# A change to a kernel

A Trainium2 kernel in Tile for eight cores. Each change is traced through the code before it is run; then its result is given, and at the end why.

## The inputs

From the reference program:

~~~python
kernel_name = 'mk_cond_resid_d2_seqx_r4_e79b26'
~~~

The reference program's inputs, by name, type and shape, before any split over the cores:

~~~text
x: bfloat16 [2, 1024, 256]
cond_1024: bfloat16 [2, 256]
L0_cond_W_in: bfloat16 [256, 256]
L0_cond_b_in: bfloat16 [256]
L0_cond_Wih0: bfloat16 [768, 256]
L0_cond_Whh0: bfloat16 [768, 256]
L0_cond_bih0: bfloat16 [768]
L0_cond_bhh0: bfloat16 [768]
L0_cond_Wih1: bfloat16 [768, 256]
L0_cond_Whh1: bfloat16 [768, 256]
L0_cond_bih1: bfloat16 [768]
L0_cond_bhh1: bfloat16 [768]
L0_cond_W_out: bfloat16 [256, 256]
L0_cond_b_out: bfloat16 [256]
L0_cond_W_gate: bfloat16 [256, 256]
L0_cond_b_gate: bfloat16 [256]
L1_cond_router_W: bfloat16 [512, 8]
L1_cond_router_bias: bfloat16 [8]
L1_cond_w1: bfloat16 [256, 512]
L1_cond_w3: bfloat16 [256, 512]
L1_cond_w2: bfloat16 [512, 256]
L1_cond_W1e: bfloat16 [8, 256, 256]
L1_cond_W2e: bfloat16 [8, 256, 256]
~~~

## The kernel

This version passes the check below.

~~~python
import contextlib
import ml_dtypes
import numpy as np
import concourse.bass as bass
import concourse.tile as tile
from concourse import mybir
from concourse.masks import make_identity
BF = mybir.dt.bfloat16
F32 = mybir.dt.float32
ACT = mybir.ActivationFunctionType
ALU = mybir.AluOpType
AX = mybir.AxisListType
W = 32
OWN = 256
N = W + OWN
NB = 4
CB = N // NB
K1 = 5
K2 = 5
TOL = 2.0 ** -6
def input_shard_spec():
    return {}
def kernel(tc, ins, outs):
    nc = tc.nc
    pid = nc.partition_id()
    x = ins["x"].rearrange("b t c -> (b t) c")
    cond = ins["cond_1024"]
    out = outs[0].rearrange("b t c -> (b t) c")
    p0 = lambda k: ins["L0_cond_" + k]
    p1 = lambda k: ins["L1_cond_" + k]
    mask = np.zeros((8, 128), np.float32)
    mask[0::4] = 30000.0
    maskt = nc.inline_tensor(mask.astype(ml_dtypes.bfloat16), name="first_mask")
    sb = np.zeros((17, 2, 6, CB), np.float32)
    for i in range(2):
        sb[i, :, i] = sb[6 + i, :, i] = 1.0
        sb[2 + i, :, 2 + i] = sb[8 + i, :, 2 + i] = 1.0
        sb[4 + i, :, 4 + i] = 1.0
        sb[12, 0, 2 + i, :W] = 1.0
    selbt = nc.inline_tensor(sb.astype(ml_dtypes.bfloat16), name="bias_rows")
    sm_ = np.zeros((17, 2, N), np.float32)
    for i in range(2):
        sm_[13 + i, i] = sm_[15 + i, i] = 1.0
    selmt = nc.inline_tensor(sm_.astype(ml_dtypes.bfloat16), name="mix_rows")
    with contextlib.ExitStack() as st:
        cp = st.enter_context(tc.tile_pool(name="const", bufs=1))
        wk = st.enter_context(tc.tile_pool(name="work", bufs=2))
        gp = st.enter_context(tc.tile_pool(name="psum", bufs=1, space=bass.MemoryType.PSUM))
        def bank(name, shape, dt=F32, tag="m", bufs=2):
            return gp.tile(shape, dt, name=name, tag=tag, bufs=bufs)
        warm = cp.tile([128, 512], BF, name="warm")
        nc.vector.memset(warm[:], 0.0)
        ident = cp.tile([128, 128], BF, name="ident")
        nc.vector.memset(ident[:], 0.0)
        make_identity(nc, ident[:], nomemset=True)
        nc.scalar.preload_act_table(ACT.Sigmoid)
        def raw(name, n_o):
            return cp.tile([128, n_o, 256], BF, name=name)
        def load(eng, t, ap):
            eng.dma_start(out=t, in_=ap.rearrange("(o p) c -> p o c", p=128))
        win_r, wo_r, wg_r = raw("win_r", 2), raw("wo_r", 2), raw("wg_r", 2)
        wih_r = [[raw("wih0a", 3), raw("wih0b", 3)], [raw("wih1a", 3), raw("wih1b", 3)]]
        whh_r = [[raw("whh0a", 3), raw("whh0b", 3)], [raw("whh1a", 3), raw("whh1b", 3)]]
        x_tok = raw("x_tok", 2)
        x_hal = cp.tile([W, 256], BF, name="x_hal")
        vec = [cp.tile([17, 128], BF, name=f"vec{l}") for l in range(2)]
        selb = cp.tile([17, 2, 6, CB], BF, name="selb")
        selm = cp.tile([17, 2, N], BF, name="selm")
        ctxb = cp.tile([128, 256], BF, name="ctxb")
        rb = cp.tile([128, 8], BF, name="rb")
        rw = cp.tile([128, 4, 8], BF, name="rw")
        w1 = cp.tile([128, 2, 512], BF, name="w1")
        w3 = cp.tile([128, 2, 512], BF, name="w3")
        w2 = cp.tile([128, 4, 256], BF, name="w2")
        w1e = cp.tile([128, 16, 256], BF, name="w1e")
        w2e = cp.tile([128, 16, 256], BF, name="w2e")
        def vload(eng, dst, ap):
            eng.dma_start(out=dst, in_=ap.rearrange("(r c) -> r c", c=128))
        bat = pid // 4
        load(nc.scalar, win_r[:], p0("W_in"))
        load(nc.scalar, wih_r[0][0][:], p0("Wih0")[0:384, :])
        nc.sync.dma_start(out=x_tok[:], in_=x[bass.ds(pid * OWN, OWN), :].rearrange("(o p) c -> p o c", p=128))
        hoff = ((pid + 7) % 8) * OWN + (OWN - W)
        nc.sync.dma_start(out=x_hal[:], in_=x[bass.ds(hoff, W), :])
        nc.scalar.dma_start(out=selm[:], in_=selmt[:, :, :])
        vload(nc.gpsimd, vec[0][13:15, :], p0("b_in"))
        vload(nc.gpsimd, vec[0][0:6, :], p0("bih0"))
        vload(nc.gpsimd, vec[0][6:12, :], p0("bhh0"))
        nc.sync.dma_start(out=vec[0][15:17, :], in_=cond[bass.ds(bat, 1), :].rearrange("a (r c) -> (a r) c", c=128))
        nc.sync.dma_start(out=vec[0][12:13, :], in_=maskt[bass.ds(pid, 1), :])
        load(nc.sync, wih_r[0][1][:], p0("Wih0")[384:768, :])
        nc.scalar.dma_start(out=selb[:], in_=selbt[:, :, :, :])
        load(nc.sync, whh_r[0][0][:], p0("Whh0")[0:384, :])
        load(nc.sync, whh_r[0][1][:], p0("Whh0")[384:768, :])
        vload(nc.gpsimd, vec[1][0:6, :], p0("bih1"))
        vload(nc.gpsimd, vec[1][6:12, :], p0("bhh1"))
        vload(nc.gpsimd, vec[1][13:15, :], p0("b_gate"))
        vload(nc.gpsimd, vec[1][15:17, :], p0("b_out"))
        nc.sync.dma_start(out=vec[1][12:13, :], in_=maskt[bass.ds(pid, 1), :])
        for i in range(2):
            load(nc.sync, wih_r[1][i][:], p0("Wih1")[i * 384:(i + 1) * 384, :])
            load(nc.sync, whh_r[1][i][:], p0("Whh1")[i * 384:(i + 1) * 384, :])
        nc.sync.dma_start(out=ctxb[:], in_=cond[bass.ds(bat, 1), :].broadcast_to([128, 256]))
        load(nc.sync, wg_r[:], p0("W_gate"))
        load(nc.sync, wo_r[:], p0("W_out"))
        nc.gpsimd.dma_start(out=rb[:], in_=p1("router_bias").rearrange("(a c) -> a c", a=1).broadcast_to([128, 8]))
        nc.gpsimd.dma_start(out=rw[:], in_=p1("router_W").rearrange("(k p) e -> p k e", p=128))
        load(nc.sync, w1[:], p1("w1"))
        load(nc.sync, w3[:], p1("w3"))
        load(nc.sync, w2[:], p1("w2"))
        nc.sync.dma_start(out=w1e[:], in_=p1("W1e").rearrange("e (k p) c -> p (e k) c", p=128))
        nc.sync.dma_start(out=w2e[:], in_=p1("W2e").rearrange("e (k p) c -> p (e k) c", p=128))
        for i in range(8):
            pw = bank("pw", [128, 512])
            nc.tensor.matmul(pw[:], lhsT=warm[:, 0:128], rhs=warm[:], start=True, stop=True)
        cpy = {"act": nc.scalar.copy, "dve": nc.vector.tensor_copy}
        def transpose_w(name, parts, engs, tags=("m", "m")):
            m = parts[0].shape[1]
            t = cp.tile([128, 2, len(parts) * m * 128], BF, name=name)
            for i, r in enumerate(parts):
                pt = bank("pt", [128, 2, m, 128], BF, tag=tags[i], bufs=2 if tags[i] == "m" else 1)
                for k in range(2):
                    for q in range(m):
                        nc.tensor.transpose(pt[:, k, q, :], r[:, q, k * 128:(k + 1) * 128], ident[:])
                cpy[engs[i]](out=t[:, :, i * m * 128:(i + 1) * m * 128], in_=pt[:].rearrange("p k q c -> p k (q c)"))
            return t
        winT = transpose_w("winT", [win_r], ("act",))
        xT = cp.tile([128, 2, N], BF, name="xT")
        for k in range(2):
            pt = bank("ptx", [128, N], BF, tag=f"pa{k}", bufs=1)
            for a in range(2):
                nc.tensor.transpose(pt[:, W + a * 128:W + (a + 1) * 128], x_tok[:, a, k * 128:(k + 1) * 128], ident[:])
            nc.tensor.transpose(pt[:, 0:W], x_hal[:, k * 128:(k + 1) * 128], ident[0:W, 0:W])
            cpy[("dve", "act")[k]](out=xT[:, k, :], in_=pt[:])
        mix = cp.tile([128, 2, N], BF, name="mix")
        for o in range(2):
            pm = bank("pm", [128, N], tag=f"pb{o}", bufs=1)
            for k in range(2):
                nc.tensor.matmul(pm[:], lhsT=winT[:, k, o * 128:(o + 1) * 128], rhs=xT[:, k, :], start=(k == 0), stop=False)
            nc.tensor.matmul(pm[:], lhsT=vec[0][:], rhs=selm[:, o, :], start=False, stop=True)
            nc.scalar.activation(out=mix[:, o, :], in_=pm[:], func=ACT.Tanh)
        XG = [cp.tile([128, 8, N], BF, name=f"xg{l}") for l in range(2)]
        wihT = [transpose_w("wih0T", wih_r[0], ("dve", "act")), None]
        whhT = [None, None]
        cols = cp.tile([128, 2, 17], F32, name="cols")
        def columns(l):
            pv = bank("pv", [128, 18], BF)
            nc.tensor.transpose(pv[:, 0:17], vec[l][:], ident[0:17, 0:17])
            nc.scalar.copy(out=cols[:, l], in_=pv[:, 0:17])
            for o in range(2):
                nc.vector.tensor_scalar(out=XG[l][:, 2 + o, :], in0=warm[:, 0:N], scalar1=cols[:, l, 10 + o:11 + o], scalar2=None, op0=ALU.add)
        HB = [[cp.tile([128, 2, CB + 2], BF, name=f"hb{l}{j}") for j in range(NB)] for l in range(2)]
        ZB = [cp.tile([128, 2, CB + 2], BF, name=f"zb{j}") for j in range(NB)]
        BB = [cp.tile([128, 2, CB + 2], BF, name=f"bb{j}") for j in range(NB)]
        for j in range(NB):
            nc.gpsimd.memset(ZB[j][:, :, 0:2], 0.0)
            nc.gpsimd.memset(BB[j][:, :, 0:2], 0.0)
        blk = lambda j: slice(j * CB, (j + 1) * CB)
        flat = lambda t: t[:].rearrange("p c t -> p (c t)")
        HL = [[cp.tile([128, 2, CB + 2], BF, name=f"hl{l}{j}") for j in range(NB)] for l in range(2)]
        diff = [cp.tile([128, NB, 2, CB], BF, name=f"diff{l}") for l in range(2)]
        chk = cp.tile([128, 10], F32, name="chk")
        steps = [(l, it, j) for l, K in ((0, K1), (1, K2)) for it in range(K) for j in range(NB)]
        live = {}
        def put(s):
            if s >= len(steps):
                return
            l, it, j = steps[s]
            pa = bank(f"pa{j}", [128, 4, CB], tag=f"pa{s % 3}", bufs=1)
            pb = bank(f"pb{j}", [128, 4, CB], tag=f"pb{s % 3}", bufs=1)
            if it == 0:
                v = 0 if j == 0 else 1
                nc.tensor.matmul(pa[:, 0:2], lhsT=vec[l][:], rhs=selb[:, v, 0:2], start=True, stop=False, skip_group_check=True)
                nc.tensor.matmul(pb[:], lhsT=vec[l][:], rhs=selb[:, v, 2:6], start=True, stop=False, skip_group_check=True)
            else:
                nc.tensor.matmul(pa[:], lhsT=ident[:], rhs=XG[l][:, 0:4, blk(j)], start=True, stop=False, skip_group_check=True)
                nc.tensor.matmul(pb[:], lhsT=ident[:], rhs=XG[l][:, 4:8, blk(j)], start=True, stop=False, skip_group_check=True)
            live[s] = dict(pa=pa, pb=pb)
        def project(s):
            l, it, j = steps[s]
            pa, pb = live[s]["pa"], live[s]["pb"]
            for o in (0, 1, 4, 5, 2, 3) if it else range(6):
                dst = pa[:, o] if o < 2 else pa[:, o - 2] if it and o >= 4 else pb[:, o - 2]
                for k in range(2):
                    if it:
                        w, h = whhT[l], HB[l][j][:, k, 1:CB + 1]
                    else:
                        w, h = wihT[l], (HL[0][j][:, k, 2:] if l else mix[:, k, blk(j)])
                    nc.tensor.matmul(dst, lhsT=w[:, k, o * 128:(o + 1) * 128], rhs=h, start=False, stop=(k == 1), skip_group_check=True)
        def reset(s):
            l, it, j = steps[s]
            d = live[s]
            d["r"] = wk.tile([128, 2, CB], BF, name=f"r{j}")
            nc.scalar.activation(out=d["r"][:], in_=d["pa"][:, 0:2], func=ACT.Sigmoid)
        def update(s):
            l, it, j = steps[s]
            d = live[s]
            nc.scalar.activation(out=ZB[j][:, :, 2:], in_=d["pb"][:, 0:2], func=ACT.Sigmoid)
            d["zc"] = wk.tile([128, 2, CB], BF, name=f"zc{j}")
            nc.gpsimd.tensor_scalar(out=d["zc"][:], in0=ZB[j][:, :, 2:], scalar1=-1.0, scalar2=1.0, op0=ALU.mult, op1=ALU.add)
            if it == 0:
                nc.scalar.copy(out=XG[l][:, 4:8, blk(j)], in_=d["pb"][:])
        def times(s):
            l, it, j = steps[s]
            d = live[s]
            d["t"] = wk.tile([128, 2, CB], BF, name=f"t{j}")
            nc.vector.tensor_mul(out=d["t"][:], in0=d["pa"][:, 2:4] if it else XG[l][:, 2:4, blk(j)], in1=d["r"][:])
            if it == 0:
                nc.vector.tensor_copy(out=XG[l][:, 0:2, blk(j)], in_=d["pa"][:, 0:2])
        def join(s):
            d = live[s]
            nc.tensor.matmul(d["pb"][:, 2:4], lhsT=ident[:], rhs=d["t"][:], start=False, stop=True, skip_group_check=True)
        def candidate(s):
            j = steps[s][2]
            d = live[s]
            d["n"] = wk.tile([128, 2, CB], BF, name=f"n{j}")
            nc.scalar.activation(out=d["n"][:], in_=d["pb"][:, 2:4], func=ACT.Tanh)
        def blend(s):
            j = steps[s][2]
            d = live[s]
            nc.vector.tensor_mul(out=BB[j][:, :, 2:], in0=d["zc"][:], in1=d["n"][:])
        def scan(s):
            l, it, j = steps[s]
            h = (HL if it == (K1, K2)[l] - 1 else HB)[l][j]
            nc.vector.tensor_tensor_scan(out=flat(h), data0=flat(ZB[j]), data1=flat(BB[j]), initial=0.0, op0=ALU.mult, op1=ALU.add)
            if j + 1 < NB:
                nc.gpsimd.tensor_copy(out=BB[j + 1][:, :, 1:2], in_=h[:, :, CB + 1:CB + 2])
            live.pop(s)
        def record(l):
            for j in range(NB):
                nc.gpsimd.tensor_tensor(out=diff[l][:, j], in0=HL[l][j][:, :, 2:], in1=HB[l][j][:, :, 2:], op=ALU.subtract)
            nc.vector.tensor_reduce(out=chk[:, l:l + 1], in_=diff[l][:].rearrange("p j c t -> p (j c t)"), axis=AX.X, op=ALU.max, apply_absolute_value=True)
            nc.gpsimd.tensor_copy(out=chk[:, 2 + 2 * l:4 + 2 * l], in_=HL[l][NB - 1][:, :, CB + 1])
            nc.gpsimd.tensor_copy(out=chk[:, 6 + 2 * l:8 + 2 * l], in_=HL[l][0][:, :, W + 1])
        jobs = {}
        def later_transpose(name, parts):
            t = cp.tile([128, 2, 768], BF, name=name)
            def piece(i, k):
                pt = bank("pt", [128, 3, 128], BF)
                for q in range(3):
                    nc.tensor.transpose(pt[:, q, :], parts[i][:, q, k * 128:(k + 1) * 128], ident[:])
                nc.vector.tensor_copy(out=t[:, k, i * 384:(i + 1) * 384], in_=pt[:].rearrange("p q c -> p (q c)"))
            return t, [lambda i=i, k=k: piece(i, k) for i in range(2) for k in range(2)]
        columns(0)
        whhT[0] = transpose_w("whh0T", whh_r[0], ("act", "dve"))
        wihT[1], pieces = later_transpose("wih1T", wih_r[1])
        whhT[1], more = later_transpose("whh1T", whh_r[1])
        for i, f in enumerate(pieces + more + [lambda: columns(1)]):
            jobs[4 + i] = f
        ident3 = cp.tile([128, 128], BF, name="ident3")
        sel = cp.tile([8, 8, 128], BF, name="sel")
        iota8 = cp.tile([128, 8], F32, name="iota8")
        ctxc = cp.tile([128, 2, 128], BF, name="ctxc")
        gs = cp.tile([128, 2], F32, name="gs")
        woT = cp.tile([128, 2, 256], BF, name="woT")
        def gate_sum(o):
            junk = wk.tile([128, 256], BF, name="junk")
            nc.vector.scalar_tensor_tensor(out=junk[:], in0=wg_r[:, o], scalar=1.0, in1=ctxb[:], op0=ALU.mult, op1=ALU.mult, accum_out=gs[:, o:o + 1])
        def gate_end():
            nc.gpsimd.tensor_add(out=gs[:], in0=gs[:], in1=cols[:, 1, 13:15])
            nc.scalar.activation(out=gs[:], in_=gs[:], func=ACT.Sigmoid)
            nc.gpsimd.tensor_scalar(out=gs[:], in0=gs[:], scalar1=1.0, scalar2=None, op0=ALU.add)
        def out_w(k):
            pt = bank("pwo", [128, 2, 128], BF)
            for o in range(2):
                nc.tensor.transpose(pt[:, o, :], wo_r[:, o, k * 128:(k + 1) * 128], ident[:])
            nc.scalar.activation(out=woT[:, k, :], in_=pt[:].rearrange("p o c -> p (o c)"), func=ACT.Copy, scale=gs[:, k:k + 1])
        late = [lambda: gate_sum(0), lambda: gate_sum(1), gate_end, lambda: out_w(0), lambda: out_w(1)]
        late += [lambda: nc.gpsimd.tensor_scalar(out=ident3[:], in0=ident[:], scalar1=3.0, scalar2=None, op0=ALU.mult),
                 lambda: nc.gpsimd.iota(iota8[:], pattern=[[1, 8]], base=0, channel_multiplier=0, allow_small_or_imprecise_dtypes=True)]
        late += [lambda k=k: nc.gpsimd.tensor_copy(out=ctxc[:, k], in_=cols[:, 0, 15 + k:16 + k].broadcast_to([128, 128])) for k in range(2)]
        late += [lambda i=i: nc.gpsimd.tensor_copy(out=sel[:, 4 * i:4 * i + 4], in_=ident[0:8, 4 * i:4 * i + 4].unsqueeze(2).broadcast_to([8, 4, 128])) for i in range(2)]
        for i, f in enumerate(late):
            jobs[4 * K1 + 4 + i] = f
        E = mybir.EngineType
        S = len(steps)
        with tc.manual_schedule(engines={E.PE, E.Activation, E.DVE, E.Pool}):
            put(0)
            for i in range(S + 2):
                if i < S:
                    project(i)
                    reset(i)
                    update(i)
                if 0 <= i - 1 < S:
                    join(i - 1)
                    candidate(i - 1)
                if i < S:
                    times(i)
                if 0 <= i - 2:
                    scan(i - 2)
                if 0 <= i - 1 < S:
                    blend(i - 1)
                put(i + 1)
                if i in jobs:
                    jobs[i]()
        f2 = lambda n: cp.tile([128, 2, 8], F32, name=n)
        w8 = lambda ap: ap.broadcast_to([128, 2, 8])
        he = [cp.tile([128, 2, OWN], BF, name=f"he{e}") for e in range(8)]
        hg = [cp.tile([128, 2, OWN], BF, name=f"hg{e}") for e in range(8)]
        x2 = cp.tile([128, 2, OWN], BF, name="x2")
        x2l = cp.tile([128, 2, OWN], BF, name="x2l")
        s, ss, mx, ixf, m0, m1, sm, mh = (f2(n) for n in ("s", "ss", "mx", "ixf", "m0", "m1", "sm", "mh"))
        ix = cp.tile([128, 2, 8], mybir.dt.uint32, name="ix")
        den, ok, hf = (cp.tile([128, 2], F32, name=n) for n in ("den", "ok", "hf"))
        gt = cp.tile([128, 2, 8], BF, name="gt")
        hs = cp.tile([128, 4, OWN], BF, name="hs")
        gT = cp.tile([8, OWN], BF, name="gT")
        gb = cp.tile([128, 8, OWN], BF, name="gb")
        bo = [cols[:, 1, 15:16], cols[:, 1, 16:17]]
        def moe(xs, hcols, wo, ctx, done, routed=None, warmup=False):
            pT = [bank(f"pT{o}", [128, OWN], tag=f"pa{o}", bufs=1) for o in range(2)]
            for o in range(2):
                nc.tensor.matmul(pT[o][:], lhsT=ident[:], rhs=xs[:, o], start=True, stop=False, skip_group_check=True)
            if warmup:
                pw = bank("pw", [128, 512])
                for _ in range(6):
                    nc.tensor.matmul(pw[:, 0:256], lhsT=warm[:, 0:128], rhs=warm[:, 0:256], start=True, stop=True)
            for c, n, h in hcols:
                for o in range(2):
                    for k in range(2):
                        nc.tensor.matmul(pT[o][:, c:c + n], lhsT=wo(k, o), rhs=h(k), start=False, stop=(k == 1), skip_group_check=True)
            nc.vector.tensor_scalar(out=x2[:, 0], in0=pT[0][:], scalar1=bo[0], scalar2=None, op0=ALU.add)
            nc.scalar.activation(out=x2[:, 1], in_=pT[1][:], func=ACT.Identity, bias=bo[1])
            for o in range(2):
                nc.vector.scalar_tensor_tensor(out=x2l[:, o], in0=pT[o][:], scalar=bo[o], in1=x2[:, o], op0=ALU.add, op1=ALU.subtract)
            qs = []
            def shared(half):
                q1 = bank("q1", [128, 2, OWN], tag=("pa2", "pb1")[half], bufs=1)
                q3 = bank("q3", [128, 2, OWN], tag=("pb0", "pb2")[half], bufs=1)
                for q, w in ((q1, w1), (q3, w3)):
                    for i in range(2):
                        o = 2 * half + i
                        for k in range(2):
                            nc.tensor.matmul(q[:, i], lhsT=w[:, k, o * 128:(o + 1) * 128], rhs=x2[:, k, :], start=(k == 0), stop=(k == 1))
                th = wk.tile([128, 2, OWN], BF, name="th")
                nc.scalar.activation(out=th[:], in_=q1[:], func=ACT.Tanh, scale=0.5)
                t1 = wk.tile([128, 2, OWN], F32, name="t1")
                qs.append((th, q1, q3, t1))
            def silu(n):
                half, part, i = n // 4, n // 2 % 2, n % 2
                th, q1, q3, t1 = qs[half]
                if part == 0:
                    nc.vector.scalar_tensor_tensor(out=t1[:, i], in0=th[:, i], scalar=1.0, in1=q1[:, i], op0=ALU.add, op1=ALU.mult)
                else:
                    nc.vector.scalar_tensor_tensor(out=hs[:, 2 * half + i], in0=t1[:, i], scalar=0.5, in1=q3[:, i], op0=ALU.mult, op1=ALU.mult)
            shared(0)
            pr = bank("pr", [128, 2, 8])
            for a in range(2):
                tk = slice(a * 128, (a + 1) * 128)
                ops = [(ctx(k), rw[:, 2 + k]) for k in range(2)] + [(x2[:, k, tk], rw[:, k]) for k in range(2)] + [(x2l[:, k, tk], rw[:, k]) for k in range(2)]
                for i, (lt, r) in enumerate(ops):
                    nc.tensor.matmul(pr[:, a], lhsT=lt, rhs=r, start=(i == 0), stop=(i == len(ops) - 1), skip_group_check=True)
            nc.scalar.activation(out=s[:], in_=pr[:], func=ACT.Sigmoid)
            shared(1)
            silu(0)
            silu(1)
            nc.vector.tensor_add(out=ss[:], in0=s[:], in1=w8(rb[:].unsqueeze(1)))
            for a in range(2):
                nc.vector.max(out=mx[:, a], in_=ss[:, a])
            silu(2)
            for a in range(2):
                nc.vector.max_index(out=ix[:, a], in_max=mx[:, a], in_values=ss[:, a])
            silu(3)
            nc.vector.tensor_copy(out=ixf[:], in_=ix[:])
            io = w8(iota8[:].unsqueeze(1))
            nc.vector.tensor_tensor(out=m0[:], in0=io, in1=w8(ixf[:, :, 0:1]), op=ALU.is_equal)
            nc.vector.tensor_tensor(out=m1[:], in0=io, in1=w8(ixf[:, :, 1:2]), op=ALU.is_equal)
            silu(4)
            nc.vector.tensor_add(out=m0[:], in0=m0[:], in1=m1[:])
            silu(5)
            nc.vector.tensor_mul(out=sm[:], in0=s[:], in1=m0[:])
            nc.vector.tensor_reduce(out=den[:], in_=sm[:], axis=AX.X, op=ALU.add)
            silu(6)
            nc.vector.tensor_scalar(out=ok[:], in0=den[:], scalar1=1e-9, scalar2=None, op0=ALU.is_gt)
            nc.vector.tensor_scalar(out=den[:], in0=den[:], scalar1=1e-9, scalar2=None, op0=ALU.add)
            nc.vector.tensor_scalar(out=hf[:], in0=ok[:], scalar1=-0.5, scalar2=0.5, op0=ALU.mult, op1=ALU.add)
            nc.vector.reciprocal(out=den[:], in_=den[:])
            nc.vector.tensor_mul(out=mh[:], in0=m0[:], in1=w8(hf[:].unsqueeze(2)))
            nc.vector.tensor_mul(out=den[:], in0=den[:], in1=ok[:])
            silu(7)
            for a in range(2):
                nc.vector.scalar_tensor_tensor(out=gt[:, a], in0=sm[:, a], scalar=den[:, a:a + 1], in1=mh[:, a], op0=ALU.mult, op1=ALU.add)
            tags = ("pa0", "pa1", "pa2", "pb0", "m", "m", "pa0", "pa1")
            pb_tags = ("pb1", "pb2", "pa2", "pb0")
            def expert(e):
                q = bank("qe", [128, 2, OWN], tag=tags[e], bufs=2 if tags[e] == "m" else 1)
                for i in range(2):
                    for k in range(2):
                        nc.tensor.matmul(q[:, i], lhsT=w1e[:, 2 * e + k, i * 128:(i + 1) * 128], rhs=x2[:, k, :], start=(k == 0), stop=(k == 1))
                return q
            def gelu(e, q):
                nc.scalar.activation(out=he[e][:], in_=q[:], func=ACT.Gelu)
            acc = [None, None]
            def combine(a, ops, start=False, stop=False):
                for i, (cols_, lt, r) in enumerate(ops):
                    nc.tensor.matmul(acc[a][:, cols_], lhsT=lt[:, a * 128:(a + 1) * 128], rhs=r, start=(start and i == 0), stop=(stop and i == len(ops) - 1), skip_group_check=True)
            def spread(e2):
                pb = bank("pb", [128, 2, OWN], tag=pb_tags[e2], bufs=1)
                for i in range(2):
                    nc.tensor.matmul(pb[:, i], lhsT=sel[:, 2 * e2 + i, :], rhs=gT[:], start=True, stop=True)
                nc.scalar.copy(out=gb[:, 2 * e2:2 * e2 + 2, :], in_=pb[:])
                for e in (2 * e2, 2 * e2 + 1):
                    nc.vector.tensor_mul(out=hg[e][:], in0=he[e][:], in1=gb[:, e:e + 1, :].broadcast_to([128, 2, OWN]))
            for e in range(6):
                gelu(e, expert(e))
            q6, q7 = expert(6), expert(7)
            pg = bank("pgt", [8, OWN], BF, tag="pb2", bufs=1)
            for a in range(2):
                nc.tensor.transpose(pg[:, a * 128:(a + 1) * 128], gt[:, a, :], ident[:])
            nc.vector.tensor_copy(out=gT[:], in_=pg[:])
            spread(0)
            gelu(6, q6)
            spread(1)
            gelu(7, q7)
            full = slice(0, 256)
            for a in range(2):
                acc[a] = bank("acc", [128, 256])
                combine(a, [(slice(0, 128), x2[:, 0], ident3[:]), (slice(128, 256), x2[:, 1], ident3[:])], start=True)
                combine(a, [(full, hs[:, i], w2[:, i, :]) for i in range(4)])
            second = lambda a, es, **kw: combine(a, [(full, hg[e][:, i], w2e[:, 2 * e + i, :]) for e in es for i in range(2)], **kw)
            spread(2)
            second(0, (0, 1))
            spread(3)
            second(1, (0,))
            second(0, (2, 3))
            second(1, (1,))
            second(0, (4, 5))
            second(1, (2,))
            second(0, (6, 7), stop=True)
            done(0, acc[0])
            second(1, (3, 4, 5, 6, 7), stop=True)
            done(1, acc[1])
            if routed:
                routed()
        def stepwise():
            T = 1024
            with tc.tile_pool(name="steps", bufs=1) as fp:
                xa = fp.tile([128, 16, 256], BF, name="f_xa")
                nc.sync.dma_start(out=xa[:], in_=x.rearrange("(o p) c -> p o c", p=128))
                xt = fp.tile([128, 2, 2 * T], BF, name="f_xt")
                src = fp.tile([128, 2, 2 * T], BF, name="f_src")
                ys = fp.tile([128, 2, 2 * T], BF, name="f_ys")
                xg = fp.tile([128, 6, 2 * T], BF, name="f_xg")
                for q in range(16):
                    pt = bank("f_pt", [128, 2, 128], BF)
                    for k in range(2):
                        nc.tensor.transpose(pt[:, k], xa[:, q, k * 128:(k + 1) * 128], ident[:])
                    nc.scalar.copy(out=xt[:, :, q * 128:(q + 1) * 128], in_=pt[:])
                cr = fp.tile([4, 128], BF, name="f_cr")
                nc.sync.dma_start(out=cr[:], in_=cond.rearrange("b (r c) -> (b r) c", c=128))
                cc_ = fp.tile([128, 2, 2], F32, name="f_cc")
                pc = bank("f_pc", [128, 4], BF)
                nc.tensor.transpose(pc[:], cr[:], ident[0:4, 0:4])
                nc.scalar.copy(out=cc_[:].rearrange("p b o -> p (b o)"), in_=pc[:])
                mb = fp.tile([128, 2, 2], F32, name="f_mb")
                nc.vector.tensor_tensor(out=mb[:], in0=cc_[:], in1=cols[:, 0:1, 13:15].broadcast_to([128, 2, 2]), op=ALU.add)
                gbias = fp.tile([128, 2, 6], F32, name="f_gbias")
                nc.vector.tensor_copy(out=gbias[:], in_=cols[:, :, 0:6])
                nc.vector.tensor_add(out=gbias[:, :, 0:4], in0=cols[:, :, 0:4], in1=cols[:, :, 6:10])
                for c in range(8):
                    tk = slice(c * 256, (c + 1) * 256)
                    for o in range(2):
                        pm = bank("f_pm", [128, 256])
                        for k in range(2):
                            nc.tensor.matmul(pm[:], lhsT=winT[:, k, o * 128:(o + 1) * 128], rhs=xt[:, k, tk], start=(k == 0), stop=(k == 1))
                        nc.scalar.activation(out=src[:, o, tk], in_=pm[:], func=ACT.Tanh, bias=mb[:, c // 4, o:o + 1])
                hf32 = fp.tile([128, 2, 2], F32, name="f_h")
                hbf = fp.tile([128, 2, 2], BF, name="f_hb")
                rz = fp.tile([128, 4, 2], F32, name="f_rz")
                nn = fp.tile([128, 2, 2], F32, name="f_n")
                at = lambda t, lo, hi, i: t[:].rearrange("p o (b t) -> p o b t", b=2)[:, lo:hi, :, bass.ds(i, 1)]
                for l in range(2):
                    inp = (src, ys)[l]
                    for c in range(8):
                        tk = slice(c * 256, (c + 1) * 256)
                        for o in range(6):
                            pm = bank("f_pm", [128, 256])
                            for k in range(2):
                                nc.tensor.matmul(pm[:], lhsT=wihT[l][:, k, o * 128:(o + 1) * 128], rhs=inp[:, k, tk], start=(k == 0), stop=(k == 1))
                            nc.scalar.activation(out=xg[:, o, tk], in_=pm[:], func=ACT.Identity, bias=gbias[:, l, o:o + 1])
                    nc.vector.memset(hf32[:], 0.0)
                    nc.vector.memset(hbf[:], 0.0)
                    with tc.For_i(0, T, 1) as i:
                        pg = bank("f_pg", [128, 6, 2])
                        for o in range(6):
                            for k in range(2):
                                nc.tensor.matmul(pg[:, o], lhsT=whhT[l][:, k, o * 128:(o + 1) * 128], rhs=hbf[:, k, :], start=(o == 0 and k == 0), stop=(k == 1), skip_group_check=True)
                        nc.vector.tensor_tensor(out=rz[:].unsqueeze(3), in0=pg[:, 0:4].unsqueeze(3), in1=at(xg, 0, 4, i), op=ALU.add)
                        nc.scalar.activation(out=rz[:], in_=rz[:], func=ACT.Sigmoid)
                        nc.vector.tensor_tensor(out=nn[:], in0=pg[:, 4:6], in1=cols[:, l, 10:12].unsqueeze(2).broadcast_to([128, 2, 2]), op=ALU.add)
                        nc.vector.tensor_mul(out=nn[:], in0=nn[:], in1=rz[:, 0:2])
                        nc.vector.tensor_tensor(out=nn[:].unsqueeze(3), in0=nn[:].unsqueeze(3), in1=at(xg, 4, 6, i), op=ALU.add)
                        nc.scalar.activation(out=nn[:], in_=nn[:], func=ACT.Tanh)
                        nc.vector.tensor_sub(out=hf32[:], in0=hf32[:], in1=nn[:])
                        nc.vector.tensor_mul(out=hf32[:], in0=hf32[:], in1=rz[:, 2:4])
                        nc.vector.tensor_add(out=hf32[:], in0=hf32[:], in1=nn[:])
                        nc.vector.tensor_copy(out=hbf[:], in_=hf32[:])
                        nc.vector.tensor_copy(out=at(ys, 0, 2, i), in_=hbf[:].unsqueeze(3))
                wgT = transpose_w("f_wgT", [wg_r], ("act",))
                cb = fp.tile([128, 2, 2], BF, name="f_cb")
                nc.vector.tensor_copy(out=cb[:], in_=cc_[:])
                xs = fp.tile([128, 2, OWN], BF, name="f_xs")
                hcur = fp.tile([128, 2, OWN], BF, name="f_hs")
                res = fp.tile([128, 2, 256], BF, name="f_res")
                for b in range(2):
                    pgs = bank("f_pgs", [128, 2])
                    for o in range(2):
                        for k in range(2):
                            nc.tensor.matmul(pgs[:, o:o + 1], lhsT=wgT[:, k, o * 128:(o + 1) * 128], rhs=cb[:, b, k:k + 1], start=(o == 0 and k == 0), stop=(k == 1), skip_group_check=True)
                    g = fp.tile([128, 2], F32, name=f"f_g{b}")
                    nc.vector.tensor_add(out=g[:], in0=pgs[:], in1=cols[:, 1, 13:15])
                    nc.scalar.activation(out=g[:], in_=g[:], func=ACT.Sigmoid)
                    nc.vector.tensor_scalar(out=g[:], in0=g[:], scalar1=1.0, scalar2=None, op0=ALU.add)
                    wo = fp.tile([128, 2, 256], BF, name=f"f_wo{b}")
                    pt = bank("f_pwo", [128, 2, 2, 128], BF)
                    for k in range(2):
                        for o in range(2):
                            nc.tensor.transpose(pt[:, k, o, :], wo_r[:, o, k * 128:(k + 1) * 128], ident[:])
                        nc.scalar.activation(out=wo[:, k, :], in_=pt[:, k].rearrange("p o c -> p (o c)"), func=ACT.Copy, scale=g[:, k:k + 1])
                    ctx = fp.tile([128, 2, 128], BF, name=f"f_ctx{b}")
                    nc.vector.tensor_copy(out=ctx[:], in_=cc_[:, b].unsqueeze(2).broadcast_to([128, 2, 128]))
                    with tc.For_i(0, T // OWN, 1) as i:
                        nc.vector.tensor_copy(out=xs[:], in_=xt[:, :, bass.ds(b * T + i * OWN, OWN)])
                        nc.vector.tensor_copy(out=hcur[:], in_=ys[:, :, bass.ds(b * T + i * OWN, OWN)])
                        def keep(a, acc):
                            nc.vector.tensor_scalar(out=res[:, a], in0=acc[:], scalar1=1.0 / 3.0, scalar2=None, op0=ALU.mult)
                        moe(xs, [(0, OWN, lambda k: hcur[:, k, :])], lambda k, o: wo[:, k, o * 128:(o + 1) * 128], lambda k: ctx[:, k], keep)
                        nc.sync.dma_start(out=out[bass.ds(b * T + i * OWN, OWN), :].rearrange("(a p) c -> p a c", p=128), in_=res[:])
        own = ((0, W, CB),) + tuple((j, 0, CB) for j in range(1, NB))
        mine = [cp.tile([128, 256], BF, name=f"mine{a}") for a in range(2)]
        every = [cp.tile([128, 8, 256], BF, name=f"every{a}") for a in range(2)]
        chks = cp.tile([128, 8, 10], F32, name="chks")
        flag = cp.tile([1, 1], mybir.dt.int32, name="flag")
        out_a = out.rearrange("(r a p) c -> a p r c", a=2, p=128)
        with tc.collective(replica_groups=[list(range(8))], shared_outs=[every[0][:], every[1][:], chks[:]], sems=3) as cc:
            sems = cc.sems
            incs = [None, None, None]
            def routed():
                record(0)
                record(1)
                incs[2] = cc.remote_dma_broadcast_einops(chks[:], chk[:], remote_sem=sems[2], repeat="R p f -> S p R f")
            def done(a, acc):
                nc.vector.tensor_scalar(out=mine[a][:], in0=acc[:], scalar1=1.0 / 3.0, scalar2=None, op0=ALU.mult)
                incs[a] = cc.remote_dma_broadcast_einops(every[a][:], mine[a][:], remote_sem=sems[a], repeat="R p f -> S p R f")
            with tc.manual_schedule(engines={E.PE, E.Activation, E.DVE}):
                moe(xT[:, :, W:N], [(max(0, j * CB - W), b - a, lambda k, j=j, a=a, b=b: HL[1][j][:, k, 2 + a:2 + b]) for j, a, b in own],
                    lambda k, o: woT[:, k, o * 128:(o + 1) * 128], lambda k: ctxc[:, k], done, routed, warmup=True)
            cc.wait_inc(sems[2], incs[2], acquire=[chks[:]])
            for a in range(2):
                cc.wait_inc(sems[a], incs[a], acquire=[every[a][:]])
                nc.sync.dma_start(out=out_a[a], in_=every[a][:])
        seam = cp.tile([128, 2, 3, 4], F32, name="seam")
        grp = chks[:].rearrange("p (g r) f -> p g r f", g=2)
        for g in range(2):
            nc.vector.tensor_tensor(out=seam[:, g], in0=grp[:, g, 0:3, 2:6], in1=grp[:, g, 1:4, 6:10], op=ALU.subtract)
        okt = cp.tile([128, 40], F32, name="okt")
        nc.vector.tensor_scalar(out=okt[:, 0:16].rearrange("p (r f) -> p r f", f=2), in0=chks[:, :, 0:2], scalar1=TOL, scalar2=None, op0=ALU.is_le)
        nc.vector.tensor_mul(out=seam[:], in0=seam[:], in1=seam[:])
        nc.vector.tensor_scalar(out=okt[:, 16:40], in0=seam[:].rearrange("p g r f -> p (g r f)"), scalar1=TOL * TOL, scalar2=None, op0=ALU.is_le)
        okp = cp.tile([128, 2], BF, name="okp")
        nc.vector.memset(okp[:, 1:2], 1.0)
        with nc.allow_low_precision("0 or 1"):
            nc.vector.tensor_reduce(out=okp[:, 0:1], in_=okt[:], axis=AX.X, op=ALU.min)
        pf = bank("pf", [1, 1])
        nc.tensor.matmul(pf[:], lhsT=okp[:, 0:1], rhs=okp[:, 1:2], start=True, stop=True)
        nc.vector.tensor_copy(out=flag[:], in_=pf[:])
        good = nc.values_load(flag[:], min_val=0, max_val=128)
        with tc.If(good < 128):
            stepwise()
~~~

## The check

Each version is built for the chip and then run in the instruction-level simulator with its race detector on. The run must end, and the outputs must be finite and agree with the reference within bounds. A version can fail by a data race, a semaphore race, a deadlock, NaN or inf, wrong values, a read of memory that it has not written, or a refusal by the build. The simulator fills memory that was never written with NaN and refuses most reads of bytes that still belong to an earlier tile. Tile gives a tile its slot at its first write; tiles of one tag take their slots in the order in which the code first writes them, while other ready work may be reordered; a deadlock over slots is found when the kernel is built. The race detector takes semaphore waits and drains, with what follows from them, as order. Queue order serves between TensorE's matmuls and transposes, except in the row-tile case below; on another engine it does not order a compute instruction's write after an earlier compute instruction's read, whatever the distance. It also counts as data races, when nothing orders them, two engines on one PSUM bank and 32-partition quadrant, reads included; two matmuls from different row tiles of one tiling mode into one bank and quadrant; and two Pool instructions in which different Q7 cores both read or both write the same 16 partitions, the cores being counted from each operand's start partition. A wait on an engine's compute instruction covers its earlier compute instructions. Most reads of SBUF or PSUM bytes last written under another tensor's name are refused, padding included.

## Change 1, to the kernel above

~~~diff
--- before.py
+++ after.py
@@ -88,7 +88,7 @@
         vload(nc.gpsimd, vec[0][6:12, :], p0("bhh0"))
         nc.sync.dma_start(out=vec[0][15:17, :], in_=cond[bass.ds(bat, 1), :].rearrange("a (r c) -> (a r) c", c=128))
         nc.sync.dma_start(out=vec[0][12:13, :], in_=maskt[bass.ds(pid, 1), :])
-        load(nc.sync, wih_r[0][1][:], p0("Wih0")[384:768, :])
+        load(nc.scalar, wih_r[0][1][:], p0("Wih0")[384:768, :])
         nc.scalar.dma_start(out=selb[:], in_=selbt[:, :, :, :])
         load(nc.sync, whh_r[0][0][:], p0("Whh0")[0:384, :])
         load(nc.sync, whh_r[0][1][:], p0("Whh0")[384:768, :])
@@ -110,7 +110,7 @@
         load(nc.sync, w2[:], p1("w2"))
         nc.sync.dma_start(out=w1e[:], in_=p1("W1e").rearrange("e (k p) c -> p (e k) c", p=128))
         nc.sync.dma_start(out=w2e[:], in_=p1("W2e").rearrange("e (k p) c -> p (e k) c", p=128))
-        for i in range(8):
+        for i in range(7):
             pw = bank("pw", [128, 512])
             nc.tensor.matmul(pw[:], lhsT=warm[:, 0:128], rhs=warm[:], start=True, stop=True)
         cpy = {"act": nc.scalar.copy, "dve": nc.vector.tensor_copy}
@@ -124,23 +124,27 @@
                         nc.tensor.transpose(pt[:, k, q, :], r[:, q, k * 128:(k + 1) * 128], ident[:])
                 cpy[engs[i]](out=t[:, :, i * m * 128:(i + 1) * m * 128], in_=pt[:].rearrange("p k q c -> p k (q c)"))
             return t
-        winT = transpose_w("winT", [win_r], ("act",))
+        winT = transpose_w("winT", [win_r], ("dve",))
         xT = cp.tile([128, 2, N], BF, name="xT")
         for k in range(2):
             pt = bank("ptx", [128, N], BF, tag=f"pa{k}", bufs=1)
             for a in range(2):
                 nc.tensor.transpose(pt[:, W + a * 128:W + (a + 1) * 128], x_tok[:, a, k * 128:(k + 1) * 128], ident[:])
             nc.tensor.transpose(pt[:, 0:W], x_hal[:, k * 128:(k + 1) * 128], ident[0:W, 0:W])
-            cpy[("dve", "act")[k]](out=xT[:, k, :], in_=pt[:])
+            cpy[("act", "dve")[k]](out=xT[:, k, :], in_=pt[:])
         mix = cp.tile([128, 2, N], BF, name="mix")
+        pms = []
         for o in range(2):
             pm = bank("pm", [128, N], tag=f"pb{o}", bufs=1)
             for k in range(2):
                 nc.tensor.matmul(pm[:], lhsT=winT[:, k, o * 128:(o + 1) * 128], rhs=xT[:, k, :], start=(k == 0), stop=False)
             nc.tensor.matmul(pm[:], lhsT=vec[0][:], rhs=selm[:, o, :], start=False, stop=True)
-            nc.scalar.activation(out=mix[:, o, :], in_=pm[:], func=ACT.Tanh)
+            pms.append(pm)
+        for c in (slice(0, N // 2), slice(N // 2, N)):
+            for o in range(2):
+                nc.scalar.activation(out=mix[:, o, c], in_=pms[o][:, c], func=ACT.Tanh)
         XG = [cp.tile([128, 8, N], BF, name=f"xg{l}") for l in range(2)]
-        wihT = [transpose_w("wih0T", wih_r[0], ("dve", "act")), None]
+        wihT = [transpose_w("wih0T", wih_r[0], ("dve", "dve")), None]
         whhT = [None, None]
         cols = cp.tile([128, 2, 17], F32, name="cols")
         def columns(l):
@@ -242,11 +246,11 @@
                 nc.vector.tensor_copy(out=t[:, k, i * 384:(i + 1) * 384], in_=pt[:].rearrange("p q c -> p (q c)"))
             return t, [lambda i=i, k=k: piece(i, k) for i in range(2) for k in range(2)]
         columns(0)
-        whhT[0] = transpose_w("whh0T", whh_r[0], ("act", "dve"))
+        whhT[0], first = later_transpose("whh0T", whh_r[0])
         wihT[1], pieces = later_transpose("wih1T", wih_r[1])
         whhT[1], more = later_transpose("whh1T", whh_r[1])
-        for i, f in enumerate(pieces + more + [lambda: columns(1)]):
-            jobs[4 + i] = f
+        for i, f in enumerate(first + pieces + more + [lambda: columns(1)]):
+            jobs[i] = f
         ident3 = cp.tile([128, 128], BF, name="ident3")
         sel = cp.tile([8, 8, 128], BF, name="sel")
         iota8 = cp.tile([128, 8], F32, name="iota8")
@@ -307,7 +311,7 @@
         gT = cp.tile([8, OWN], BF, name="gT")
         gb = cp.tile([128, 8, OWN], BF, name="gb")
         bo = [cols[:, 1, 15:16], cols[:, 1, 16:17]]
-        def moe(xs, hcols, wo, ctx, done, routed=None, warmup=False):
+        def moe(xs, hcols, wo, ctx, done, routed=None, checked=None, warmup=False):
             pT = [bank(f"pT{o}", [128, OWN], tag=f"pa{o}", bufs=1) for o in range(2)]
             for o in range(2):
                 nc.tensor.matmul(pT[o][:], lhsT=ident[:], rhs=xs[:, o], start=True, stop=False, skip_group_check=True)
@@ -380,6 +384,8 @@
             silu(7)
             for a in range(2):
                 nc.vector.scalar_tensor_tensor(out=gt[:, a], in0=sm[:, a], scalar=den[:, a:a + 1], in1=mh[:, a], op0=ALU.mult, op1=ALU.add)
+            if routed:
+                record(0)
             tags = ("pa0", "pa1", "pa2", "pb0", "m", "m", "pa0", "pa1")
             pb_tags = ("pb1", "pb2", "pa2", "pb0")
             def expert(e):
@@ -408,6 +414,9 @@
             for a in range(2):
                 nc.tensor.transpose(pg[:, a * 128:(a + 1) * 128], gt[:, a, :], ident[:])
             nc.vector.tensor_copy(out=gT[:], in_=pg[:])
+            if routed:
+                record(1)
+                routed()
             spread(0)
             gelu(6, q6)
             spread(1)
@@ -426,12 +435,12 @@
             second(1, (1,))
             second(0, (4, 5))
             second(1, (2,))
+            if checked:
+                checked()
             second(0, (6, 7), stop=True)
             done(0, acc[0])
             second(1, (3, 4, 5, 6, 7), stop=True)
             done(1, acc[1])
-            if routed:
-                routed()
         def stepwise():
             T = 1024
             with tc.tile_pool(name="steps", bufs=1) as fp:
@@ -536,34 +545,33 @@
             sems = cc.sems
             incs = [None, None, None]
             def routed():
-                record(0)
-                record(1)
                 incs[2] = cc.remote_dma_broadcast_einops(chks[:], chk[:], remote_sem=sems[2], repeat="R p f -> S p R f")
+            def checked():
+                cc.wait_inc(sems[2], incs[2], acquire=[chks[:]])
+                seam = cp.tile([128, 2, 3, 4], F32, name="seam")
+                grp = chks[:].rearrange("p (g r) f -> p g r f", g=2)
+                for g in range(2):
+                    nc.vector.tensor_tensor(out=seam[:, g], in0=grp[:, g, 0:3, 2:6], in1=grp[:, g, 1:4, 6:10], op=ALU.subtract)
+                okt = cp.tile([128, 40], F32, name="okt")
+                nc.vector.tensor_scalar(out=okt[:, 0:16].rearrange("p (r f) -> p r f", f=2), in0=chks[:, :, 0:2], scalar1=TOL, scalar2=None, op0=ALU.is_le)
+                nc.vector.tensor_mul(out=seam[:], in0=seam[:], in1=seam[:])
+                nc.vector.tensor_scalar(out=okt[:, 16:40], in0=seam[:].rearrange("p g r f -> p (g r f)"), scalar1=TOL * TOL, scalar2=None, op0=ALU.is_le)
+                okp = cp.tile([128, 2], BF, name="okp")
+                nc.vector.memset(okp[:, 1:2], 1.0)
+                with nc.allow_low_precision("0 or 1"):
+                    nc.vector.tensor_reduce(out=okp[:, 0:1], in_=okt[:], axis=AX.X, op=ALU.min)
+                pf = bank("pf", [1, 1], tag="pa0", bufs=1)
+                nc.tensor.matmul(pf[:], lhsT=okp[:, 0:1], rhs=okp[:, 1:2], start=True, stop=True)
+                nc.vector.tensor_copy(out=flag[:], in_=pf[:])
             def done(a, acc):
                 nc.vector.tensor_scalar(out=mine[a][:], in0=acc[:], scalar1=1.0 / 3.0, scalar2=None, op0=ALU.mult)
                 incs[a] = cc.remote_dma_broadcast_einops(every[a][:], mine[a][:], remote_sem=sems[a], repeat="R p f -> S p R f")
             with tc.manual_schedule(engines={E.PE, E.Activation, E.DVE}):
                 moe(xT[:, :, W:N], [(max(0, j * CB - W), b - a, lambda k, j=j, a=a, b=b: HL[1][j][:, k, 2 + a:2 + b]) for j, a, b in own],
-                    lambda k, o: woT[:, k, o * 128:(o + 1) * 128], lambda k: ctxc[:, k], done, routed, warmup=True)
-            cc.wait_inc(sems[2], incs[2], acquire=[chks[:]])
+                    lambda k, o: woT[:, k, o * 128:(o + 1) * 128], lambda k: ctxc[:, k], done, routed, checked, warmup=True)
             for a in range(2):
                 cc.wait_inc(sems[a], incs[a], acquire=[every[a][:]])
                 nc.sync.dma_start(out=out_a[a], in_=every[a][:])
-        seam = cp.tile([128, 2, 3, 4], F32, name="seam")
-        grp = chks[:].rearrange("p (g r) f -> p g r f", g=2)
-        for g in range(2):
-            nc.vector.tensor_tensor(out=seam[:, g], in0=grp[:, g, 0:3, 2:6], in1=grp[:, g, 1:4, 6:10], op=ALU.subtract)
-        okt = cp.tile([128, 40], F32, name="okt")
-        nc.vector.tensor_scalar(out=okt[:, 0:16].rearrange("p (r f) -> p r f", f=2), in0=chks[:, :, 0:2], scalar1=TOL, scalar2=None, op0=ALU.is_le)
-        nc.vector.tensor_mul(out=seam[:], in0=seam[:], in1=seam[:])
-        nc.vector.tensor_scalar(out=okt[:, 16:40], in0=seam[:].rearrange("p g r f -> p (g r f)"), scalar1=TOL * TOL, scalar2=None, op0=ALU.is_le)
-        okp = cp.tile([128, 2], BF, name="okp")
-        nc.vector.memset(okp[:, 1:2], 1.0)
-        with nc.allow_low_precision("0 or 1"):
-            nc.vector.tensor_reduce(out=okp[:, 0:1], in_=okt[:], axis=AX.X, op=ALU.min)
-        pf = bank("pf", [1, 1])
-        nc.tensor.matmul(pf[:], lhsT=okp[:, 0:1], rhs=okp[:, 1:2], start=True, stop=True)
-        nc.vector.tensor_copy(out=flag[:], in_=pf[:])
         good = nc.values_load(flag[:], min_val=0, max_val=128)
         with tc.If(good < 128):
             stepwise()
~~~

### Trace

1. Hunks in order.
 - `wih_r[0][1]` load moves from the sync to the scalar queue.
 - Warm matmuls go from 8 to 7 (tag `m`).
 - `winT` copies on DVE. `xT` k=0 copies on ACT and k=1 on DVE (tags `pa0`, `pa1`).
 - The mix Tanh becomes four half-width ACT calls over `pms` (tags `pb0`, `pb1`).
 - Both `wih0T` copies go to DVE.
 - `whhT[0]` is built by `later_transpose`, in jobs 0..3; jobs start at 0.
 - `moe` gains `checked`. `record(0)` and `record(1)`+`routed()` move up, and `checked()` is called before `second(0, (6, 7))`.
 - The seam/flag code moves into `checked`, `pf` goes to tag `pa0`, and the wait on `sems[2]` moves with it.

2. Load and warm-up. `wih_r[0][1]` keeps its destination and source `Wih0[384:768]`, and its readers are the transposes of `wih0T`, which Tile orders after the DMA. Seven `pw` tiles instead of eight only change which of the two `m` slots comes next. `pw` has no reader. Neither edit leaves an open question.

3. Copy engines. `pt` for `winT` is [128,2,2,128] BF, 1024 bytes, one bank, and DVE may read PSUM and write SBUF. For `xT`, ACT reads `pa0` and DVE reads `pa1`, two different banks. Question: do transposes of `ptx` k=1 hit the bank that ACT reads? Tags `pa0` and `pa1` with `bufs=1` are separate slots, so they do not.

4. Mix halves. N=288, so the slices are 0:144 and 144:288, and with CB=72 that is two blocks each. Four writes cover `mix[:, 0:2, 0:288]`. Each `pm` is 288*4=1152 bytes in one bank, and the two groups sit in `pb0` and `pb1`, so one group's `start=True` cannot clear the other's bits. `project(0)` reads `mix[:, k, 0:72]`, written by the first two calls; `project(2)` reads 144:216, written by the last two. Question: does `put(0)` take `pb0` before the second half of `pms[0]` is read? The slot is released only after all accessors, the third activation included. That activation waits only on `pm`, never on `put(0)`, so no cycle forms.

5. Jobs. `first`, `pieces` and `more` have 4 entries each: `first` at 0..3, `pieces` at 4..7 (the same numbers as before), `more` at 8..11, `columns(1)` at 12. `late` starts at 4*5+4=24 and has 11 entries, 24..34, so no key is overwritten. S=40 and i runs to 41, so every job runs.

6. Is `whhT[0]` whole at its first reader? `project` uses it when `it` is nonzero, first at s=4, emitted at i=4. `jobs[3]` runs at the end of i=3. The pieces cover (i,k) = (0,0),(0,1),(1,0),(1,1), writing `t[:, k, 0:384]` and `t[:, k, 384:768]` for both k: all 768 columns. `project(4)` comes after all four writes in program order, so the dependency is recorded. `wihT[1]` is first read at s=20 and `whhT[1]` at s=24, after jobs 7 and 11. `columns(1)` at i=12 fills `XG[1][:, 2:4]`, first read by `times(20)`. All writes precede reads.

7. Can jobs 0..3 deadlock under the manual order? PE at i=0 issues project(0), put(1), then three transposes into an `m` slot. DVE order is times(0), then the copy. Job 2's slot needs job 0's copy, which depends on PE work already issued and on times(0), which needs `reset(0)` on ACT and project(0). At i=1, `join(0)` needs times(0), which DVE has before the job copy. Everything points backwards. `pt` is [128,3,128] BF, 768 bytes, inside a bank.

8. `record(0)` after `gt`. Pool subtracts `HL[0]` and `HB[0]`, and DVE reduces `diff[0]`. Both operands were last written by scans in the finished loop, and `HB[0]` is written at it=0..3 for K1=5. All Pool operands start at partition 0, so the cores align. `record(1)` follows the `gT` copy in the same way. Columns: l=0 gives 0, 2:4, 6:8; l=1 gives 1, 4:6, 8:10. All ten columns of `chk` are written before `routed()` sends them. DVE waits for Pool here, and Pool needs nothing from a later DVE instruction.

9. The fallback calls `moe` with five arguments, so `routed` and `checked` are None and neither record nor collective code is traced there.

10. `checked`. `incs[2]` is set by `routed()`, called earlier in the same `moe`, so it is not None. The wait `cc.wait_inc(sems[2], incs[2], acquire=[chks[:]])` still precedes the first read of `chks`. `sems[2]` carries only the chk broadcast; `sems[0]` and `sems[1]` carry the halves, so no other increment can meet the wait.

11. Does the earlier wait deadlock across cores? Each core issues its chk broadcast before its own wait in program order. The send needs `record` work, none of which depends on the wait. `done(0)` and `done(1)` now lie behind the wait on DVE, yet no peer's chk needs them. So all eight chk sends happen, then the waits clear. Which engine holds the wait is not printed. Reading received data inside the collective is what `nc.sync.dma_start(out=out_a[a], in_=every[a][:])` does after its own acquire.

12. `pf` on `pa0`. Holders in order: `pT0`, expert 0, expert 6, `pf`. Expert 6 is read by `gelu(6, q6)`, emitted before `spread(1)`, far ahead of `pf`. Both `m` slots belong to `acc[0]` and `acc[1]`, still open, so tag `m` here would have blocked; `pa0` does not. `pf`'s `start=True` clears only its own bank, leaving the two accumulation groups intact. It runs K=128 into one column, with the same bf16 operands as before.

13. PE stands at `pf` until DVE writes `okp`. DVE before that point: the `hg` products of `spread(3)`, which need `gb` from ACT and PE matmuls issued earlier. Nothing in that chain needs `second(0, (6, 7))`. Afterwards DVE copies `pf` to `flag`, then `done(0)` waits for `acc[0]`. No loop. `flag` is read by `values_load` after the collective, with its write traced earlier.

14. Tiles `seam`, `okt`, `okp` keep shape and pool and are made once, as `checked` runs once. Growth in SBUF is nil. Arithmetic for seam, okt and flag is unchanged, and all of `okt`'s 40 columns are written (0:16 and 16:40). The removed wait on `sems[2]` reappears inside `checked`; the two on `every` stay.

15. Weighing. No fault was found. The riskiest new access is the `chks` read in mid-`moe`, closed by the `wait_inc` with acquire just ahead of it; next is `pf` in `pa0`, closed by `gelu(6, q6)` being issued earlier. The remaining doubt is how the builder places a wait inside a manual schedule, which the lines do not show. The forecast is a pass.

Verdict before the run: it passes the check (chance of passing: 84 in 100).

### Result

The version passed the check.

## Why change 1 passed

A near version deadlocked:

~~~text
concourse.bass_interp.DeadlockException: Deadlock detected!
Tile pf_1822 (needed by I-1823, InstMatmult from kernel.py::564) is waiting for a slot of tag 'm' of pool 'psum' (bufs=2); all of that tag's slots are held by acc_1767, acc_1774.
If the tiles on a line above must be live at the same time, raise bufs= for their tag or give some of them another tag.
Core 0, ins I-1824, InstTensorCopy from kernel.py::565 deadlocked waiting for instruction I-1823, InstMatmult from kernel.py::564 to complete in instruction I-1824
Core 0, ins I-1825, InstMatmult from kernel.py::402 deadlocked waiting for instruction I-1823, InstMatmult from kernel.py::564 to start in instruction I-1825
[cut]
~~~

From that version to this one:

~~~diff
--- before.py
+++ after.py
@@ -561,5 +561,5 @@
                 with nc.allow_low_precision("0 or 1"):
                     nc.vector.tensor_reduce(out=okp[:, 0:1], in_=okt[:], axis=AX.X, op=ALU.min)
-                pf = bank("pf", [1, 1])
+                pf = bank("pf", [1, 1], tag="pa0", bufs=1)
                 nc.tensor.matmul(pf[:], lhsT=okp[:, 0:1], rhs=okp[:, 1:2], start=True, stop=True)
                 nc.vector.tensor_copy(out=flag[:], in_=pf[:])
~~~

The easiest place to break was `pf`. The change moves its matmul from after the collective to the middle of `moe`, between `second(1, (2,))` and `second(0, (6, 7), stop=True)`. There `acc[0]` and `acc[1]`, allocated by `bank("acc", [128, 256])` with the default tag `m` and `bufs=2`, are both still open: their last matmuls and the reads in `done` come later.

The near version left `pf` on `m`. Its message says that `pf_1822` waits for a slot of tag `m` and that all slots are held by `acc_1767, acc_1774`. PE order is fixed by `manual_schedule`, so I-1825, from another line and likely the next `combine` matmul, waits for I-1823 to start. The accumulators cannot finish, so no slot frees. The rule, that a tile waits for its tag's slot, comes from the message.

The line `pf = bank("pf", [1, 1], tag="pa0", bufs=1)` avoids this. The last earlier holder of `pa0` is expert 6, read by `gelu(6, q6)` ahead of `checked()`, with no dependence on the remaining `second` matmuls. In the kernel before the change, `pf` stood after both `done` calls, where the accumulators were already read.

The moved `chks` reads stay behind `cc.wait_inc(sems[2], incs[2], acquire=[chks[:]])`, and `routed()` issues the send earlier.

On a chip. No chip run of this version is shown, and a pass in the simulator leaves that open.

The trace in hindsight. The forecast was right. Step 12 decided it: it listed the `pa0` holders as pT0, expert 0, expert 6, `pf`, and said "tag `m` here would have blocked", which the near version's message confirms. Step 13 completes it by checking that nothing `pf` needs lies behind `second(0, (6, 7))`.



Step 11 left open "Which engine holds the wait", and step 15 kept that as its remaining doubt. By the settled facts `cc.wait_inc` executes nothing by default and holds no engine: later accesses to `chks` on this core wait, first the DVE subtraction into `seam`. The pass agrees with that.

To carry over. When a PSUM tile's first write is moved into a fixed-order stretch of code, list which tiles hold every slot of its tag there, and check that each needed release depends on nothing queued behind that write.
